# A change to a kernel

A Trainium2 kernel in raw Bass for eight cores. Each change is traced through the code before it is run; then its result is given, and at the end why.

## The inputs

The reference program's inputs, by name, type and shape, before any split over the cores:

~~~text
L0_attn_x: float32 [2, 2048, 256]
L0_attn_wq: float32 [256, 256]
L0_attn_bq: float32 [256]
L0_attn_wu: float32 [256, 256]
L0_attn_bu: float32 [256]
L0_ffn_ln_gamma: float32 [256]
L0_ffn_ln_beta: float32 [256]
L0_ffn_fc1_q: int32 [256, 1024]
L0_ffn_fc1_scales: float32 [2, 1024]
L0_ffn_fc1_bias: float32 [1024]
L0_ffn_fc2_q: int32 [1024, 256]
L0_ffn_fc2_scales: float32 [8, 256]
L0_ffn_fc2_bias: float32 [256]
~~~

## The kernel

This version passes the check below. Parts that the changes do not touch are left out, as marked.

~~~python
from contextlib import ExitStack
import numpy as np
import concourse.bass as bass
import concourse.mybir as mybir
F32 = mybir.dt.float32
F32R = mybir.dt.float32r
I32 = mybir.dt.int32
ALU = mybir.AluOpType
ACT = mybir.ActivationFunctionType
AX = mybir.AxisListType
NCORES = 8
P = 128
EMB = 256
HD = 16
CH = EMB // HD
ROWS = 512
GROUPS = ROWS // P
EH = EMB // P
PLACES = CH // EH
F = 1024
FC = F // P
# ... lines 22 to 27 left out
QT = 512
QS = P * CH // QT
VW = 32
# ... lines 31 to 38 stand in the diff
HALVES = 2 * CHUNKS
NEWTON = 3
FC1_UNITS = [("fc1", f, k) for f in range(FC) for k in range(EH)]
FC2_UNITS = [("fc2", h, f) for h in range(EH) for f in range(FC)]
UNITS = [("keys", 1), ("keys", 2), ("turn_h", 0), ("turn_h", 1), ("turn_q", 0), ("turn_q", 1), ("keys", 3)]\
    + FC1_UNITS[:3] + [("tops",)] + FC1_UNITS[3:] + [("turn_x", 0), ("turn_x", 1)] + FC2_UNITS
# ... lines 45 to 55 left out
    places, unit, projected = {}, 0, 0
    for i, (halves, before, chunks, behind) in enumerate(STEPS):
# ... lines 58 to 75 left out
WEIGHED_BEFORE = {n: chunks.start for halves, _, chunks, _ in STEPS for n in halves}
for n in range(RING, HALVES):
    assert (n - RING) // 2 < WEIGHED_BEFORE[n]
def build_program():
    nc = bass.Bass("TRN2", target_bir_lowering=False, num_devices=NCORES)
# ... lines 81 to 94 stand in the diff
            return ctx.enter_context(nc.sbuf_tensor(name, shape, dt))
        def sem(name):
            return ctx.enter_context(nc.semaphore(name))
        with ExitStack() as early:
            w1_again = early.enter_context(nc.sbuf_tensor("w1_again", [P, EH * F], I32))
            w2_again = early.enter_context(nc.sbuf_tensor("w2_again", [P, FC * EMB], I32))
            w_lo = early.enter_context(nc.sbuf_tensor("w_lo", [P, FC * EMB], F32R))
            w1_int = early.enter_context(nc.sbuf_tensor("w1_int", [P, EH * F], I32))
            w2_int = early.enter_context(nc.sbuf_tensor("w2_int", [P, FC * EMB], I32))
            key_rows = early.enter_context(nc.sbuf_tensor("key_rows", [P, CH, 2 * COPIES, 2, HD], F32R))
            query_rows = early.enter_context(nc.sbuf_tensor("query_rows", [P, CH, 2, 2, HD], F32R))
            q0_hi = early.enter_context(nc.sbuf_tensor("q0_hi", [P, CH, HD], F32R))
            q0_lo = early.enter_context(nc.sbuf_tensor("q0_lo", [P, CH, HD], F32R))
        ring = sb("ring", [P, RING, 2 * QT])
        y_hi = sb("y_hi", [P, FC, ROWS], F32R)
        y_lo = sb("y_lo", [P, FC, ROWS], F32R)
        keys = sb("keys", [P, GROUPS, CH, P], F32R)
# ... lines 112 to 118 stand in the diff
        hT = sb("hT", [P, EH, ROWS])
        hT_hi = sb("hT_hi", [P, EH, ROWS], F32R)
        hT_lo = sb("hT_lo", [P, EH, ROWS], F32R)
        wq_sb = sb("wq_sb", [P, EH, EMB])
        wu_sb = sb("wu_sb", [P, EH, EMB])
# ... lines 124 to 129 stand in the diff
        own_diag = sb("own_diag", [P, LATER, P])
        q_sq = sb("q_sq", [P, GROUPS, EMB])
        y_tanh_sb = sb("y_tanh_sb", [P, 2, ROWS])
        y_sb = sb("y_sb", [P, 2, ROWS])
        y_pre = sb("y_pre", [P, 3, ROWS])
        u = sb("u", [P, EH, ROWS])
# ... lines 136 to 138 left out
        ones = sb("ones", [P, P])
# ... lines 140 to 142 left out
        ln_mv = sb("ln_mv", [P, GROUPS, 2])
        ln_half = sb("ln_half", [P, 2 * GROUPS])
        ln_rstd = sb("ln_rstd", [P, 2 * GROUPS])
# ... lines 146 to 156 left out
        res = sb("res", [P, 2, EH, P])
        acc_T = sb("acc_T", [P, QT])
        attn = sb("attn", [P, EH, P])
# ... lines 160 to 166 stand in the diff
        half_max = q_hi[:, 0, 0, :].bitcast(F32).rearrange("p (t h) -> p t h", h=2)
        row_max = q_hi[:, 0, 1, 0:CHUNKS].bitcast(F32)
# ... lines 169 to 171 left out
        gate = hn[:, :, :].rearrange("p g e -> p (g e)").rearrange("p (h n) -> p h n", h=EH)
        gate_den = q_sq[:, :, :].rearrange("p g e -> p (g e)").rearrange("p (h n) -> p h n", h=EH)
        at = 0
# ... lines 175 to 178 left out
        bq_c, bu_c, gamma_c, beta_c, b2_c = (column(EH) for _ in range(5))
# ... lines 180 to 182 left out
        scores_ps = ctx.enter_context(nc.psum_tensor("scores", [P, SCORE_SLOTS * 2 * QT], F32))
        accs_ps = ctx.enter_context(nc.psum_tensor("accs", [P, 2 * QT], F32))
# ... lines 185 to 192 stand in the diff
        bq_loaded = sem("bq_loaded")
        ident_ready = sem("ident_ready")
        ones_ready = sem("ones_ready")
        ones_r_ready = sem("ones_r_ready")
        value_ones_ready = sem("value_ones_ready")
        x0_cols_loaded = sem("x0_cols_loaded")
# ... lines 199 to 204 stand in the diff
        first_centred = sem("first_centred")
        centred = sem("centred")
        ln_step = [sem("ln_first_step"), sem("ln_rest_step")]
        xn_ready = sem("xn_ready")
        hn_ready = sem("hn_ready")
        q_rows_ready = sem("q_rows_ready")
        q0_hi_ready = sem("q0_hi_ready")
        q0_lo_ready = sem("q0_lo_ready")
        key_hi_spread = [sem("key_hi_first_spread"), sem("key_hi_rest_spread")]
        key_lo_spread = [sem("key_lo_first_spread"), sem("key_lo_rest_spread")]
        query_hi_spread = sem("query_hi_spread")
# ... lines 216 to 222 stand in the diff
        stacked = [None] + [sem(f"stacked{g}") for g in range(1, GROUPS)]
        q_sq_ready = sem("q_sq_ready")
        values_ready = sem("values_ready")
# ... lines 226 to 271 left out
        def rows_of(g):
            return slice(g * P, (g + 1) * P)
# ... lines 274 to 281 left out
        def s_place(g, h):
            return acc_ps[g % 2][:, h * P:(h + 1) * P] if g < GROUPS - 1 else bank[h][:, 0:P]
# ... lines 284 to 290 stand in the diff
        def spread_queries(part, half):
            return query_rows[:, half * CH // 2:(half + 1) * CH // 2, part, :, :]
        def row_part(part, which):
            n = which.stop - which.start
# ... lines 295 to 304 stand in the diff
            sp.dma_start(wu_sb[:, :, :], wu_t).then_inc(late_loaded, 16)
            def stack(g, part, key_place, query_place):
                flat = part[:, g - 1, :, :].bitcast(F32)
                for copy in range(COPIES):
                    for place in key_place:
                        start = copy * K_ROWS + place * HD
# ... lines 311 to 317 left out
            for g in range(1, GROUPS):
                sp.wait_ge(q_hi_ready, 1 if g < LATER else 2)
                stack(g, q_hi, (0, 2), (0, 1))
                sp.wait_ge(q_lo_ready, 1 if g < LATER else 2)
                stack(g, q_lo, (1, 3), (2, 3))
            def store(again):
                for g in range(GROUPS):
                    if g < GROUPS - 1:
                        sp.wait_ge(res_ready, again * (GROUPS - 1) + g + 1)
                    else:
                        sp.wait_ge(last_res_ready, EH * (again + 1))
# ... lines 329 to 339 left out
            with sp.If(is_wide):
                sp.dma_start(w1_again[:, :], fc1_q).then_inc(w_loaded[0], 16)
                sp.dma_start(w2_again[:, :], fc2_q).then_inc(w_loaded[1], 16)
                sp.wait_ge(neg_ready, 2)
# ... lines 344 to 346 left out
                for b in range(2):
                    sp.wait_ge(stored[b], 2 * 16 * GROUPS // 2)
        @block.gpsimd
        def _(pool):
            pool.memset(ones[:, :], 1.0).then_inc(ones_ready, 1)
# ... lines 352 to 356 left out
            pool.memset(values[:, :, :, HD:VW], 1.0).then_inc(value_ones_ready, 1)
            pool.wait_ge(ones_ready, 1)
            pool.tensor_scalar(ones_r[:, :], ones[0:2, :], 1.0, 0.0, ALU.mult, ALU.add).then_inc(ones_r_ready, 1)
            def square(g):
                pool.wait_ge(values_ready, g + 1)
                pool.tensor_tensor(q_sq[:, g, :].rearrange("p (c d) -> p c d", d=HD), values[:, g, :, 0:HD],
                                   values[:, g, :, 0:HD], ALU.mult).then_inc(q_sq_ready, 1)
            def round_weights(n):
                pool.wait_ge(w_loaded[n], 16)
                pool.tensor_scalar((w1_hi, w2_hi)[n][:, :], (w1_int, w2_int)[n][:, :], -128.0, 1.0,
                                   ALU.add, ALU.mult).then_inc(w_hi_ready, 1)
            pool.wait_ge(q0_hi_ready, 1)
            for half in range(2):
                pool.tensor_scalar(spread_queries(0, half), q0_hi[:, half * CH // 2:(half + 1) * CH // 2, :].bitcast(F32).unsqueeze(2)
                                   .to_broadcast([P, CH // 2, 2, HD]), 1.0, 0.0, ALU.mult, ALU.add).then_inc(query_hi_spread, 1)
            pool.wait_ge(own_diag_ready, 1)
# ... lines 373 to 384 stand in the diff
                                 q_rows[:, g, :].rearrange("p (h d c) -> p h c d", h=EH, d=HD)).then_inc(values_ready, 1)
                square(g)
            for h in range(EH):
                pool.wait_ge(side_free, side_count(0, ("turn_h", h)))
                pool.tensor_scalar(hT_hi[:, h, :], hT[:, h, :], 1.0, 0.0, ALU.mult, ALU.add).then_inc(hT_hi_ready, 1)
# ... lines 390 to 396 stand in the diff
                    n = again * FC + f
                    pool.wait_ge(y_ready, n + 1)
                    pool.tensor_scalar(y_hi[:, f, :], y[f % 2], 1.0, 0.0, ALU.mult, ALU.add).then_inc(y_hi_ready, 1)
                    pool.wait_ge(y_hi_ready, n + 1)
                    pool.tensor_tensor(y_lo[:, f, :], y[f % 2], y_hi[:, f, :].bitcast(F32), ALU.subtract)\
# ... lines 402 to 410 left out
            def finish(again):
                for g in range(GROUPS - 1):
# ... lines 413 to 415 left out
                        pool.wait_ge(stored[g % 2], 16 * (again * 2 + g // 2))
# ... lines 417 to 423 stand in the diff
            pool.wait_ge(x_cols_loaded, 16)
# ... lines 425 to 428 left out
            with pool.If(is_wide):
                feed_forward(1)
                pool.wait_ge(gate_ready, 2 * GROUPS)
# ... lines 432 to 445 stand in the diff
            act.activation(q_sq[:, 0, :].rearrange("p (c d) -> p c d", d=HD), values[:, 0, :, 0:HD], ACT.Square)\
                .then_inc(q_sq_ready, 1)
            act.wait_ge(q0_lo_ready, 1)
            for half in range(2):
                act.activation(spread_queries(1, half), q0_lo[:, half * CH // 2:(half + 1) * CH // 2, :].bitcast(F32).unsqueeze(2)
# ... lines 451 to 459 stand in the diff
                if n >= 2:
# ... lines 461 to 489 left out
        @block.vector
        def _(dve):
            by_place = "p (h d c) -> p c h d"
            rows_by_place = "p (c h) d -> p c h d"
            def inverse_deviation(step, count, first, last):
                part = slice(first, last)
                dve.wait_ge(step, count)
                dve.tensor_scalar(ln_rstd[:, part].bitcast(I32), ln_half[:, part].bitcast(I32), 1, None,
                                  ALU.logical_shift_right).then_inc(step, 1)
                yield
                dve.wait_ge(step, count + 1)
                dve.tensor_scalar(ln_rstd[:, part].bitcast(I32), ln_rstd[:, part].bitcast(I32), -1.0,
                                  RSQRT_GUESS, ALU.mult, ALU.add).then_inc(step, 1)
                yield
                count += 2
                for _ in range(NEWTON):
                    dve.wait_ge(step, count)
                    if last - first == 1:
                        dve.scalar_tensor_tensor(out=ln_tmp[:, part], in0=ln_rstd[:, part], scalar=ln_half[:, part],
                                                 in1=ln_rstd[:, part], op0=ALU.mult, op1=ALU.mult).then_inc(step, 1)
                        yield
                        count += 1
                    else:
                        dve.tensor_tensor(ln_tmp[:, part], ln_rstd[:, part], ln_rstd[:, part], ALU.mult).then_inc(step, 1)
                        yield
                        dve.wait_ge(step, count + 1)
                        dve.tensor_tensor(ln_tmp[:, part], ln_tmp[:, part], ln_half[:, part], ALU.mult).then_inc(step, 1)
                        yield
                        count += 2
                    dve.wait_ge(step, count)
                    dve.scalar_tensor_tensor(out=ln_rstd[:, part], in0=ln_tmp[:, part], scalar=1.5,
                                             in1=ln_rstd[:, part], op0=ALU.add, op1=ALU.mult).then_inc(step, 1)
                    yield
# ... lines 523 to 537 stand in the diff
                dve.wait_ge(x_loaded[0], 16)
                dve.bn_stats(stats[:, 0, :], x_in[:, 0, :]).then_inc(step, 1)
                dve.wait_ge(step, 1)
                dve.bn_aggr(ln_mv[:, 0, :], stats[:, 0, :]).then_inc(step, 1)
                dve.wait_ge(step, 2)
                dve.tensor_scalar(ln_half[:, 0:1], ln_mv[:, 0, 1:2], EPS, -0.5, ALU.add, ALU.mult).then_inc(step, 1)
                for _ in inverse_deviation(step, 3, 0, 1):
# ... lines 545 to 552 stand in the diff
                    dve.wait_ge(step, g)
# ... lines 554 to 559 stand in the diff
                dve.wait_ge(raw_saved, 1)
                for g in range(1, 3):
                    centre(g, q_rows[:, g, :])
                    yield
                dve.tensor_scalar(ln_half[:, 1:GROUPS], ln_mv[:, 1:GROUPS, 1], EPS, -0.5, ALU.add, ALU.mult).then_inc(step, 1)
                yield
                dve.tensor_scalar(ln_half[:, GROUPS:2 * GROUPS], ln_mv[:, :, 1], -0.5 * (1.0 + EPS), -0.5 * EPS * EPS,
                                  ALU.mult, ALU.add).then_inc(step, 1)
                yield
                yield from inverse_deviation(step, 2 * LATER + 2, 1, 2 * GROUPS)
                dve.wait_ge(step, 2 * LATER + 2 + 2 + 3 * NEWTON)
                for g in range(1, GROUPS):
# ... lines 572 to 577 stand in the diff
                dve.tensor_reduce(length2[:, g, :], q_sq[:, g, :].rearrange("p (c d) -> p c d", d=HD), AX.X, ALU.add)\
                    .then_inc(length2_ready, 1)
            def own_tops(first, last):
                dve.wait_ge(length2_ready, last)
                dve.tensor_reduce(own_top[:, first:last], length2[:, first:last, :], AX.X, ALU.max).then_inc(own_top_ready, 1)
                dve.wait_ge(own_top_ready, min(first, 1) + 1)
# ... lines 584 to 586 left out
            def head_shifts(first, last, source):
                dve.tensor_reduce(head_top[:, first:last], source.rearrange("p (g n) -> p g n", n=P), AX.X, ALU.max)\
                    .then_inc(head_top_ready, 1)
                dve.wait_ge(head_top_ready, min(first, 1) + 1)
                dve.tensor_scalar(shift[:, first:last], head_top[:, first:last], -SCALE, None, ALU.mult)\
# ... lines 592 to 603 stand in the diff
            dve.wait_ge(values_ready, 1)
            dve.tensor_tensor(q0_lo[:, :, :], values[:, 0, :, 0:HD], q0_hi[:, :, :].bitcast(F32), ALU.subtract)\
                .then_inc(q0_lo_ready, 1)
# ... lines 607 to 610 left out
            own_tops(0, 1)
            dve.wait_ge(key_bank_turned, 1)
# ... lines 613 to 622 stand in the diff
            def save_keys0(i):
                dve.wait_ge(side_in_psum, side_count(0, ("keys", i)))
# ... lines 625 to 628 left out
            def split_q(i):
                unit, first, last = ("turn_q", i), (0, 2)[i], (2, 3)[i]
                part = bank_of(0, unit)[:, 0:(last - first) * EMB].rearrange("p (g h n) -> p g h n", h=EH, n=P)
                dve.wait_ge(side_in_psum, side_count(0, unit))
                dve.tensor_copy(q_hi[:, first:last, :, :], part).then_inc(q_hi_ready, 1)
# ... lines 634 to 638 left out
            def halve_scales():
                dve.wait_ge(cols_loaded, 16)
                dve.tensor_scalar(b2_half[:, :], b2_c, 0.5, None, ALU.mult).then_inc(halves_ready, 1)
                dve.tensor_scalar(s2_quarter[:, :, :].rearrange("p h f -> p (h f)"), s2_c, 0.25, None, ALU.mult)\
                    .then_inc(halves_ready, 1)
            def turn_x(h):
# ... lines 645 to 647 left out
                dve.tensor_scalar(x_half[:, h, :], bank_of(0, unit), b2_half[:, h:h + 1], None, ALU.add).then_inc(side_free, 1)
            def turn_h(h):
                unit = ("turn_h", h)
                dve.wait_ge(side_in_psum, side_count(0, unit))
                dve.tensor_scalar(hT[:, h, :], bank_of(0, unit), gamma_c[:, h:h + 1], beta_c[:, h:h + 1],
                                  ALU.mult, ALU.add).then_inc(side_free, 1)
# ... lines 654 to 689 left out
            def normalise(again, g):
# ... lines 691 to 705 left out
                for k in range(EH):
                    mine = slice(k * blocks, (k + 1) * blocks)
                    dve.wait_ge(rden_ready, EH * n + k + 1)
                    dve.tensor_tensor(attn[:, k, :].rearrange("p (s m d) -> p s m d", m=2, d=HD),
                                      tokens[:, mine, 0:HD].rearrange("p (m s) d -> p s m d", m=2),
                                      rden[:, mine].rearrange("p (m s) -> p s m", m=2).unsqueeze(3)
                                      .to_broadcast([P, blocks // 2, 2, HD]), ALU.mult).then_inc(attn_ready, 1)
                if n:
                    dve.wait_ge(s_in_psum, EH * n)
                for k in range(EH):
                    dve.wait_ge(attn_ready, EH * n + k + 1)
                    dve.transpose(attn_T[:, k, :], attn[:, k, :]).then_inc(attn_T_ready, 1)
            def save_s(again, g):
# ... lines 719 to 726 left out
                for h in range(EH):
                    dve.wait_ge(s_in_psum, EH * n + h + 1)
                    s_part, bias = s_place(g, h), bu_c[:, h:h + 1]
                    if g < GROUPS - 1:
                        dve.tensor_scalar(s_cols[:, g, h, :], s_part, bias, None, ALU.add).then_inc(s_saved, 1)
                    else:
                        dve.scalar_tensor_tensor(out=s_cols[:, g, h, :], in0=s_part, scalar=bias, in1=gate[:, h, rows_of(g)],
                                                 op0=ALU.add, op1=ALU.mult).then_inc(s_saved, 1)
# ... lines 735 to 741 stand in the diff
                    dve.wait_ge(w_hi_ready, part + 1)
                    dve.tensor_reduce(w_top[:, part:part + 1], (w1_hi, w2_hi)[part][:, :].bitcast(F32), AX.X, ALU.max,
# ... lines 744 to 748 left out
                dve.tensor_scalar(excess[:, 0:2], w_top[:, :], 1.0 / EXACT_INTEGER, None, ALU.mult).then_inc(excess_ready, 1)
# ... lines 750 to 753 left out
            def side(unit):
# ... lines 755 to 772 left out
                if unit in FC1_UNITS[EH + 1::EH]:
                    hidden(0, which[0] - 1)
# ... lines 775 to 783 stand in the diff
                    own_tops(1, GROUPS)
                if unit == ("fc2", 1, 0):
# ... lines 786 to 811 left out
            dve.tensor_reduce(excess_all[:, :], acc_ps[0][0:1, 0:P], AX.X, ALU.max).then_inc(excess_ready, 1)
# ... lines 813 to 817 left out
            with dve.If(is_wide):
# ... lines 819 to 844 left out
                dve.tensor_scalar(neg_hi[:, :], score_ps[2][0:CHUNKS, 0:P], -1.0, None, ALU.mult).then_inc(neg_ready, 1)
                dve.tensor_scalar(neg[:, :], score_ps[2][0:CHUNKS, 0:P], -1.0, None, ALU.mult).then_inc(row_max_turned, 1)
                dve.wait_ge(row_max_turned, 2)
                dve.wait_ge(neg_ready, 1)
                dve.tensor_tensor(neg_lo[:, :], neg[:, :], neg_hi[:, :].bitcast(F32), ALU.subtract).then_inc(neg_ready, 1)
# ... lines 850 to 853 left out
        def _(pe):
            def turn_q(g, place):
                for h in range(EH):
                    mm = pe.transpose(place[:, h * P:(h + 1) * P], q_rows[:, g, h * P:(h + 1) * P], ident[:, :])
                return mm
            def keep_warm(place, times):
                for _ in range(times):
                    pe.matmul(place[:, 0:P], ones[:, :], ones[:, :], start=True, stop=True)
            def turn_queries0(i):
                for c in range(4 * i, 4 * i + 4):
                    mm = pe.transpose(query_bank[i][:, (c % 4) * P:(c % 4 + 1) * P], query_rows[:, 2 * c:2 * c + 2, :, :, :]
                                      .bitcast(F32).rearrange("p c l r d -> p (c l r d)"), ident[:, :])
                mm.then_inc(query_bank_turned, 1)
            def turn_keys0(i):
                for t in range(4 * i, 4 * i + 4):
                    mm = pe.transpose(key_bank[i][:, (t % 4) * P:(t % 4 + 1) * P], key_rows[:, t, :, :, :].bitcast(F32)
                                      .rearrange("p r l d -> p (r l d)"), ident[:, :])
                return mm
            def head_tops(first, last, place):
                mm = pe.matmul(place, ones[:, :], own_diag[:, 0:last - first, :].rearrange("p g n -> p (g n)"),
                               start=True, stop=True)
# ... lines 875 to 892 stand in the diff
            pe.wait_ge(ident_ready, 2)
# ... lines 894 to 900 left out
            head_tops(0, 1, top0_ps).then_inc(tops_in_psum, 1)
# ... lines 902 to 904 left out
            def side(again, unit):
                n = INDEX[unit]
                place = acc_ps[1 if again else (HEAD_OF_SIDE[n] + 1) % 2]
                done = side_count(again, unit)
# ... lines 909 to 914 left out
                def side_is_free():
                    if done > 1:
                        pe.wait_ge(side_free, done - 1)
# ... lines 918 to 923 left out
                if kind == "keys":
# ... lines 925 to 929 left out
                    mm = turn_keys0(which[0])
                elif kind == "turn_q":
# ... lines 932 to 934 left out
                    for i, g in enumerate(groups):
                        mm = turn_q(g, place[:, i * EMB:(i + 1) * EMB])
                elif kind in ("turn_h", "turn_x"):
# ... lines 938 to 940 left out
                    for g in range(GROUPS):
                        mm = pe.transpose(place[:, g * P:(g + 1) * P], rows[:, g, h * P:(h + 1) * P], ident[:, :])
                elif kind == "tops":
                    pe.wait_ge(own_diag_ready, GROUPS)
                    side_is_free()
                    mm = head_tops(1, GROUPS, place[:, 0:LATER * P])
                elif kind == "fc1":
# ... lines 948 to 953 left out
                    for i, (w, lo) in enumerate(zip(w1, parts)):
                        mm = pe.matmul(place, w[:, k * F + f * P:k * F + (f + 1) * P], (hT_hi, hT_lo)[lo][:, k, :],
                                       start=(i == 0), stop=(i == len(parts) - 1))
                else:
# ... lines 958 to 963 left out
                    for i, (w, lo) in enumerate(zip(w2, parts)):
                        mm = pe.matmul(place, w[:, f * EMB + h * P:f * EMB + (h + 1) * P], (y_hi, y_lo)[lo][:, f, :],
                                       start=(i == 0), stop=(i == len(parts) - 1))
                mm.then_inc(side_in_psum, 1)
            def score(target, t, h, shifted):
                g, c = divmod(t, CH)
                for b in range(COPIES):
                    half = slice(b * K_ROWS, (b + 1) * K_ROWS)
                    mm = pe.matmul(target[:, b * QT:(b + 1) * QT], keys[half, g, c, :],
                                   queries[half, g, 4 * h:4 * h + 4, :].rearrange("p c n -> p (c n)"),
                                   start=True, stop=not shifted)
                if shifted:
                    for b in range(COPIES):
                        mm = pe.matmul(target[:, b * QT:(b + 1) * QT], ones_r[:, :], shift_rows(g)[:, b, 4 * h:4 * h + 4, :],
                                       start=False, stop=True)
                return mm
            def score_half(again, n):
                t, h = divmod(n, 2)
                g, c = divmod(t, CH)
                if not again and g == 0:
# ... lines 984 to 990 stand in the diff
                    pe.wait_ge(stacked[g], 16 * STACKS)
                if n >= SCORE_SLOTS:
                    pe.wait_ge(exped, again * HALVES + n - SCORE_SLOTS + 1)
                score(score_ps[n % SCORE_SLOTS], t, h, again).then_inc(scored, 1)
            def weigh(again, t):
                g, c = divmod(t, CH)
                if c == 0:
                    if not again:
                        pe.wait_ge(values_ready, g + 1)
                        if g == 0:
                            pe.wait_ge(value_ones_ready, 1)
                            pe.wait_ge(raw_saved, 1)
# ... lines 1003 to 1007 left out
                for q in range(QS):
                    mm = pe.matmul(acc_ps[g % 2][q * VW:(q + 1) * VW, :], values[:, g, c, :],
                                   ring[:, (2 * t + q // 2) % RING, q % 2 * QT:(q % 2 + 1) * QT], start=(c == 0), stop=(c == CH - 1),
                                   skip_group_check=True)
                if c == CH - 1:
                    mm.then_inc(pv_done, 1)
            def project(again, g):
                pe.wait_ge(late_loaded, 16)
                n = group_count(again, g)
                if g < GROUPS - 1:
# ... lines 1018 to 1020 left out
                    for h in range(EH):
                        for k in range(EH):
                            mm = pe.matmul(s_place(g, h), wu_sb[:, k, h * P:(h + 1) * P], attn_T[:, k, :],
                                           start=(k == 0), stop=(k == EH - 1))
                    mm.then_inc(s_in_psum, EH)
                else:
                    for k in range(EH):
                        pe.wait_ge(attn_T_ready, EH * n + k + 1)
                        for h in range(EH):
                            mm = pe.matmul(s_place(g, h), wu_sb[:, k, h * P:(h + 1) * P], attn_T[:, k, :],
                                           start=(k == 0), stop=(k == EH - 1))
                            if k == EH - 1:
                                mm.then_inc(s_in_psum, 1)
# ... lines 1034 to 1039 left out
                        side(again, what)
            def attention(again):
# ... lines 1042 to 1047 stand in the diff
                    side_at(again, i, True)
                if not again:
                    pe.wait_ge(side_free, SIDE)
# ... lines 1051 to 1057 stand in the diff
            is_wide = pe.value_load(wide[0:1, 0:1])
            with pe.If(is_wide):
                pe.wait_ge(s_saved, EH * GROUPS)
                pe.wait_ge(w_lo_ready, 1)
                for unit in FC1_UNITS:
# ... lines 1063 to 1066 left out
                for t in range(CHUNKS):
                    for h in range(2):
                        if t:
                            pe.wait_ge(rowmax_reduced, 2 * t + h - 1)
                        score(score_ps[h], t, h, False).then_inc(rowmax_scored, 1)
                pe.wait_ge(row_max_ready, 1)
                pe.transpose(score_ps[2][0:CHUNKS, 0:P], row_max[:, :], ident[:, :]).then_inc(row_max_turned, 1)
# ... lines 1074 to 1078 left out
def kernel(L0_attn_x, L0_attn_wq, L0_attn_bq, L0_attn_wu, L0_attn_bu, L0_ffn_ln_gamma, L0_ffn_ln_beta,
# ... lines 1080 to 1083 left out
    def by_place(a):
        a = np.asarray(a)
        return a.reshape(a.shape[:-1] + (EH, PLACES, HD)).swapaxes(-1, -2).reshape(a.shape)
    shape = L0_attn_x.shape
    x = np.asarray(L0_attn_x).reshape(NCORES, ROWS, EMB)
    wq_t = by_place(np.asarray(L0_attn_wq).T).reshape(EH, P, EMB).transpose(1, 0, 2)
    wu_t = np.asarray(L0_attn_wu).T.reshape(EH, 2, EH, 2, HD, EMB).transpose(1, 0, 3, 4, 2, 5).reshape(P, EH, EMB)
    fc1_q = np.asarray(L0_ffn_fc1_q).reshape(EH, P, F).transpose(1, 0, 2).reshape(P, EH * F)
    fc2_q = np.asarray(L0_ffn_fc2_q).reshape(FC, P, EMB).transpose(1, 0, 2).reshape(P, FC * EMB)
    s1 = np.asarray(L0_ffn_fc1_scales).reshape(EH, FC, P).transpose(2, 1, 0).reshape(P, FC * EH)
    s2 = np.asarray(L0_ffn_fc2_scales).reshape(FC, EH, P).transpose(2, 1, 0).reshape(P, EH * FC)
# ... lines 1095 to 1106 stand in the diff
    return np.ascontiguousarray(np.concatenate(rows, axis=0).reshape(shape))
~~~

## The check

Each version is built for the chip and then run in the instruction-level simulator with its race detector on. The run must end, and the outputs must be finite and agree with the reference within bounds. A version can fail by a data race, a semaphore race, a deadlock, NaN or inf, wrong values, a read of memory that it has not written, or a refusal by the build. The simulator fills memory that was never written with NaN and refuses most reads of bytes that still belong to an earlier tile. The race detector takes semaphore waits and drains, with what follows from them, as order. Queue order serves between TensorE's matmuls and transposes, except in the row-tile case below; on another engine it does not order a compute instruction's write after an earlier compute instruction's read, whatever the distance. It also counts as data races, when nothing orders them, two engines on one PSUM bank and 32-partition quadrant, reads included; two matmuls from different row tiles of one tiling mode into one bank and quadrant; and two Pool instructions in which different Q7 cores both read or both write the same 16 partitions, the cores being counted from each operand's start partition. A wait on an engine's compute instruction covers its earlier compute instructions. Most reads of SBUF or PSUM bytes last written under another tensor's name are refused, padding included.

## Change 1, to the kernel above

~~~diff
--- before.py
+++ after.py
@@ -31,8 +31,8 @@
 K_ROWS = 4 * HD
 COPIES = P // K_ROWS
 LATER = GROUPS - 1
-WARM = (9, 18)
-REST_STEPS = (2, 7)
+WARM = (8, 7, 18)
+REST_STEPS = (22, 7)
 RING = 6
 SCORE_SLOTS = 3
 CHUNKS = GROUPS * CH
@@ -81,14 +81,14 @@
     def dram(name, shape, dt=F32, kind="ExternalInput"):
         return nc.dram_tensor(name, shape, dt, kind=kind).ap()
     n_columns = 5 * EH + FC + FC * EH + EH * FC
-    x_rows = dram("x_rows", [GROUPS, P, EMB])
-    x_cols = dram("x_cols", [EH, P, ROWS])
+    x_rows = dram("x_rows", [P, GROUPS, EMB])
+    x_cols = dram("x_cols", [P, GROUPS, EH * P])
     wq_t = dram("wq_t", [P, EH, EMB])
     wu_t = dram("wu_t", [P, EH, EMB])
     fc1_q = dram("fc1_q", [P, EH * F], I32)
     fc2_q = dram("fc2_q", [P, FC * EMB], I32)
     columns = dram("columns", [P, n_columns])
-    bq_rows = dram("bq_rows", [P, EMB])
+    bq_row = dram("bq_row", [1, EMB])
     out_cols = dram("out_cols", [EH, P, ROWS], kind="ExternalOutput")
     with ExitStack() as ctx:
         def sb(name, shape, dt=F32):
@@ -112,7 +112,7 @@
         queries = sb("queries", [P, GROUPS, PLACES, P], F32R)
         values = sb("values", [P, GROUPS, CH, VW])
         x_in = sb("x_in", [P, GROUPS, EMB])
-        xT = sb("xT", [P, EH, ROWS])
+        xT = sb("xT", [P, GROUPS, EH, P])
         xn = sb("xn", [P, GROUPS, EMB])
         hn = sb("hn", [P, GROUPS, EMB])
         x_half = sb("x_half", [P, EH, ROWS])
@@ -124,6 +124,7 @@
         w1_hi = sb("w1_hi", [P, EH * F], F32R)
         w2_hi = sb("w2_hi", [P, FC * EMB], F32R)
         cols = sb("cols", [P, n_columns])
+        bq_sb = sb("bq_sb", [1, EMB])
         q_hi = sb("q_hi", [P, LATER, EH, P], F32R)
         q_lo = sb("q_lo", [P, LATER, EH, P], F32R)
         q_rows = sb("q_rows", [P, GROUPS, EMB])
@@ -160,7 +161,7 @@
         attn_T = sb("attn_T", [P, EH, P])
         minus_ones = attn[:, 0, :]
         minus_w_sum = acc_T[:, 0:EMB]
-        bq_bc = attn_T[:, :, :].rearrange("p h n -> p (h n)")
+        bq_bc = acc_T[:, EMB:2 * EMB]
         y_tanh = [y_tanh_sb[:, b, :] for b in range(2)]
         y = [y_sb[:, b, :] for b in range(2)]
         s_cols = hT[:, :, :].rearrange("p h n -> p (h n)").rearrange("p (g h n) -> p g h n", h=EH, n=P)
@@ -185,8 +186,8 @@
         score_ps = [scores_ps[:, i * 2 * QT:(i + 1) * 2 * QT] for i in range(SCORE_SLOTS)]
         acc_ps = [accs_ps[:, 0:QT], accs_ps[:, QT:2 * QT]]
         bank = [scores_ps[:, i * QT:(i + 1) * QT] for i in range(2 * SCORE_SLOTS)]
-        x_loaded = [sem(f"x_loaded{g}") for g in range(GROUPS)]
-        wq_loaded = [sem(f"wq_loaded{k}") for k in range(EH)]
+        x_loaded = [sem("x_first_loaded"), sem("x_rest_loaded")]
+        wq_loaded = sem("wq_loaded")
         cols_loaded = sem("cols_loaded")
         w_loaded = [sem("w1_loaded"), sem("w2_loaded")]
         late_loaded = sem("late_loaded")
@@ -199,6 +200,7 @@
         x_cols_loaded = sem("x_cols_loaded")
         minus_ones_ready = sem("minus_ones_ready")
         w_sum_in_psum = sem("w_sum_in_psum")
+        bq_in_psum = sem("bq_in_psum")
         w_sum_saved = sem("w_sum_saved")
         raw_in_psum = sem("raw_in_psum")
         raw_saved = sem("raw_saved")
@@ -216,7 +218,7 @@
         query_lo_spread = sem("query_lo_spread")
         query_bank_turned = sem("query_bank_turned")
         key_bank_turned = sem("key_bank_turned")
-        queries0_ready = [sem("queries0_first_ready"), sem("queries0_rest_ready")]
+        queries0_ready = sem("queries0_ready")
         keys0_ready = sem("keys0_ready")
         q_hi_ready = sem("q_hi_ready")
         q_lo_ready = sem("q_lo_ready")
@@ -284,7 +286,7 @@
         query_bank = [bank[4], bank[5]]
         key_bank = [bank[2], acc_ps[1], acc_ps[1], acc_ps[1]]
         raw_ps = [bank[0][:, 0:EMB], acc_ps[0][:, 0:EMB], acc_ps[0][:, EMB:2 * EMB], acc_ps[1][:, 0:EMB]]
-        w_sum_ps, top0_ps = bank[1][:, 0:EMB], bank[3][:, 0:P]
+        w_sum_ps, bq_ps, top0_ps = bank[1][:, 0:EMB], bank[1][:, EMB:2 * EMB], bank[3][:, 0:P]
         FIRST_KEYS, REST_KEYS = slice(0, 4), slice(4, CH)
         def spread_keys(part, which):
             return key_rows[:, which, :, part, :]
@@ -295,10 +297,10 @@
             return (q0_hi, q0_lo)[part][:, which, :].bitcast(F32).unsqueeze(2).to_broadcast([P, n, 2 * COPIES, HD])
         @block.sync
         def _(sp):
-            sp.dma_start(x_in[:, 0, :], x_rows[0]).then_inc(x_loaded[0], 16)
-            sp.dma_start(wq_sb[:, 0, :], wq_t[:, 0, :]).then_inc(wq_loaded[0], 16)
-            for g in range(1, GROUPS):
-                sp.dma_start(x_in[:, g, :], x_rows[g]).then_inc(x_loaded[g], 16)
+            sp.dma_start(x_in[:, 0, :], x_rows[:, 0, :]).then_inc(x_loaded[0], 16)
+            sp.dma_start(wq_sb[:, :, :], wq_t).then_inc(wq_loaded, 16)
+            sp.dma_start(x_in[:, 1:GROUPS, :], x_rows[:, 1:GROUPS, :]).then_inc(x_loaded[1], 16)
+            sp.wait_ge(x_loaded[1], 16)
             sp.dma_start(cols[:, :], columns).then_inc(cols_loaded, 16)
             sp.dma_start(w1_int[:, :], fc1_q).then_inc(w_loaded[0], 16)
             sp.dma_start(w2_int[:, :], fc2_q).then_inc(w_loaded[1], 16)
@@ -373,12 +375,6 @@
             pool.tensor_scalar(spread_keys(0, REST_KEYS), row_part(0, REST_KEYS), 1.0, 0.0, ALU.mult, ALU.add)\
                 .then_inc(key_hi_spread[1], 1)
             round_weights(0)
-            def normalise_rows(dst, first, done):
-                for g in range(GROUPS):
-                    pool.tensor_scalar(dst[:, g, :], x_in[:, g, :], ln_mv[:, g, 0:1], ln_rstd[:, first + g:first + g + 1],
-                                       ALU.subtract, ALU.mult).then_inc(done, 1)
-            pool.wait_ge(ln_step[1], 2 * LATER + 2 + 2 + 3 * NEWTON)
-            normalise_rows(hn, GROUPS, hn_ready)
             for g in range(1, GROUPS):
                 pool.wait_ge(q_rows_ready, g)
                 pool.tensor_copy(values[:, g, :, 0:HD].rearrange("p (c h) d -> p h c d", h=EH),
@@ -390,7 +386,6 @@
                 pool.wait_ge(hT_hi_ready, h + 1)
                 pool.tensor_tensor(hT_lo[:, h, :], hT[:, h, :], hT_hi[:, h, :].bitcast(F32), ALU.subtract)\
                     .then_inc(hT_lo_ready, 1)
-            normalise_rows(xn, 0, xn_ready)
             round_weights(1)
             def feed_forward(again):
                 for f in range(FC):
@@ -417,7 +412,7 @@
                     pool.tensor_tensor(res[:, g % 2, :, :], s_cols[:, g, :, :], gate[:, :, rows_of(g)], ALU.mult)\
                         .then_inc(gated, 1)
                     pool.wait_ge(gated, again * (GROUPS - 1) + g + 1)
-                    pool.tensor_tensor(res[:, g % 2, :, :], res[:, g % 2, :, :], xT[:, :, rows_of(g)], ALU.add)\
+                    pool.tensor_tensor(res[:, g % 2, :, :], res[:, g % 2, :, :], xT[:, g, :, :], ALU.add)\
                         .then_inc(res_ready, 1)
             feed_forward(0)
             pool.wait_ge(gate_ready, GROUPS)
@@ -432,14 +427,13 @@
                 finish(1)
         @block.scalar
         def _(act):
-            act.dma_start(xT[:, :, rows_of(0)], x_cols[:, :, rows_of(0)].rearrange("h p n -> p h n")).then_inc(x0_cols_loaded, 16)
-            act.dma_start(wq_sb[:, 1, :], wq_t[:, 1, :]).then_inc(wq_loaded[1], 16)
-            act.dma_start(xT[:, :, P:ROWS], x_cols[:, :, P:ROWS].rearrange("h p n -> p h n")).then_inc(x_cols_loaded, 16)
-            act.dma_start(bq_bc, bq_rows).then_inc(bq_loaded, 16)
+            act.dma_start(xT[:, 0, :, :].rearrange("p h n -> p (h n)"), x_cols[:, 0, :]).then_inc(x0_cols_loaded, 16)
+            act.dma_start(bq_sb[:, :], bq_row).then_inc(bq_loaded, 16)
+            act.dma_start(xT[:, 1:GROUPS, :, :].rearrange("p g h n -> p g (h n)"), x_cols[:, 1:GROUPS, :]).then_inc(x_cols_loaded, 16)
             act.wait_ge(ones_ready, 1)
             act.activation(warm_exp[:, :], ones[:, 0:1], ACT.Exp)
-            act.wait_ge(w_sum_in_psum, 1)
-            act.activation(minus_w_sum, w_sum_ps, ACT.Copy).then_inc(w_sum_saved, 1)
+            act.wait_ge(bq_in_psum, 1)
+            act.activation(acc_T[:, :], bank[1], ACT.Copy).then_inc(w_sum_saved, 1)
             act.wait_ge(q0_hi_ready, 1)
             act.activation(spread_keys(0, FIRST_KEYS), row_part(0, FIRST_KEYS), ACT.Copy).then_inc(key_hi_spread[0], 1)
             act.wait_ge(values_ready, 1)
@@ -451,9 +445,10 @@
                                .to_broadcast([P, CH // 2, 2, HD]), ACT.Copy).then_inc(query_lo_spread, 1)
             act.wait_ge(raw_in_psum, 3)
             act.activation(q_rows[:, 1:3, :].rearrange("p g e -> p (g e)"), acc_ps[0], ACT.Copy).then_inc(raw_saved, 1)
-            act.wait_ge(query_bank_turned, 1)
-            act.activation(queries[:, 0, 0:4, :].rearrange("p c n -> p (c n)"), query_bank[0], ACT.Copy)\
-                .then_inc(queries0_ready[0], 1)
+            for i in range(2):
+                act.wait_ge(query_bank_turned, i + 1)
+                act.activation(queries[:, 0, i * 4:(i + 1) * 4, :].rearrange("p c n -> p (c n)"), query_bank[i], ACT.Copy)\
+                    .then_inc(queries0_ready, 1)
             def tanh(again, f):
                 n = again * FC + f
                 act.wait_ge(side_free, side_count(again, ("fc1", f, EH - 1)))
@@ -523,15 +518,15 @@
                     count += 1
             def centre_first():
                 dve.wait_ge(raw_in_psum, 1)
-                dve.wait_ge(w_sum_saved, 1)
-                dve.scalar_tensor_tensor(out=raw_ps[0], in0=minus_w_sum, scalar=ln_mv[:, 0, 0:1], in1=raw_ps[0],
+                dve.wait_ge(w_sum_in_psum, 1)
+                dve.scalar_tensor_tensor(out=raw_ps[0], in0=w_sum_ps, scalar=ln_mv[:, 0, 0:1], in1=raw_ps[0],
                                          op0=ALU.mult, op1=ALU.add).then_inc(first_centred, 1)
             def centre(g, raw):
                 dve.scalar_tensor_tensor(out=q_rows[:, g, :], in0=minus_w_sum, scalar=ln_mv[:, g, 0:1], in1=raw,
                                          op0=ALU.mult, op1=ALU.add).then_inc(centred, 1)
             def scaled(out, layout):
                 return dve.scalar_tensor_tensor(out=out, in0=raw_ps[0].rearrange(layout, h=EH, d=HD),
-                                                scalar=ln_rstd[:, 0:1], in1=bq_bc.rearrange(layout, h=EH, d=HD),
+                                                scalar=ln_rstd[:, 0:1], in1=bq_ps.rearrange(layout, h=EH, d=HD),
                                                 op0=ALU.mult, op1=ALU.add)
             def first_norm():
                 step = ln_step[0]
@@ -545,8 +540,8 @@
                     pass
             def rest_norm():
                 step = ln_step[1]
+                dve.wait_ge(x_loaded[1], 16)
                 for g in range(1, GROUPS):
-                    dve.wait_ge(x_loaded[g], 16)
                     dve.bn_stats(stats[:, g, :], x_in[:, g, :]).then_inc(step, 1)
                     yield
                 for g in range(1, GROUPS):
@@ -554,6 +549,7 @@
                     dve.bn_aggr(ln_mv[:, g, :], stats[:, g, :]).then_inc(step, 1)
                     yield
                 dve.wait_ge(step, 2 * LATER)
+                dve.wait_ge(w_sum_saved, 1)
                 dve.wait_ge(raw_in_psum, GROUPS)
                 centre(3, raw_ps[3])
                 yield
@@ -572,6 +568,13 @@
                     dve.wait_ge(centred, LATER)
                     dve.scalar_tensor_tensor(out=q_rows[:, g, :], in0=q_rows[:, g, :], scalar=ln_rstd[:, g:g + 1], in1=bq_bc,
                                              op0=ALU.mult, op1=ALU.add).then_inc(q_rows_ready, 1)
+                    yield
+                yield from normalise_rows(hn, GROUPS, hn_ready)
+                yield from normalise_rows(xn, 0, xn_ready)
+            def normalise_rows(dst, first, done):
+                for g in range(GROUPS):
+                    dve.tensor_scalar(dst[:, g, :], x_in[:, g, :], ln_mv[:, g, 0:1], ln_rstd[:, first + g:first + g + 1],
+                                      ALU.subtract, ALU.mult).then_inc(done, 1)
                     yield
             def lengths(g):
                 dve.wait_ge(q_sq_ready, g + 1)
@@ -592,12 +595,10 @@
                     .then_inc(shift_ready, 1)
             first_norm()
             rest = rest_norm()
-            for _ in range(REST_STEPS[0]):
-                next(rest)
             centre_first()
             dve.wait_ge(first_centred, 1)
             dve.wait_ge(ln_step[0], 3 + 2 + 2 * NEWTON)
-            dve.wait_ge(bq_loaded, 16)
+            dve.wait_ge(bq_in_psum, 1)
             scaled(q0_hi[:, :, :].rearrange(rows_by_place, h=EH), by_place).then_inc(q0_hi_ready, 1)
             scaled(values[:, 0, :, 0:HD].rearrange(rows_by_place, h=EH), by_place).then_inc(values_ready, 1)
             dve.wait_ge(q0_hi_ready, 1)
@@ -613,10 +614,8 @@
             dve.tensor_copy(keys[:, 0, FIRST_KEYS, :].rearrange("p c n -> p (c n)"), key_bank[0]).then_inc(keys0_ready, 1)
             dve.wait_ge(tops_in_psum, 1)
             head_shifts(0, 1, top0_ps)
-            dve.wait_ge(query_bank_turned, 2)
-            dve.tensor_copy(queries[:, 0, 4:8, :].rearrange("p c n -> p (c n)"), query_bank[1]).then_inc(queries0_ready[1], 1)
             dve.tensor_copy(spread_keys(1, REST_KEYS), row_part(1, REST_KEYS)).then_inc(key_lo_spread[1], 1)
-            for _ in range(REST_STEPS[1]):
+            for _ in range(REST_STEPS[0]):
                 next(rest)
             def bank_of(again, unit):
                 return acc_ps[1 if again else (HEAD_OF_SIDE[INDEX[unit]] + 1) % 2]
@@ -735,7 +734,7 @@
                 if g == GROUPS - 1:
                     for h in range(EH):
                         dve.wait_ge(s_saved, EH * n + h + 1)
-                        dve.tensor_tensor(res[:, g % 2, h, :], s_cols[:, g, h, :], xT[:, h, rows_of(g)], ALU.add)\
+                        dve.tensor_tensor(res[:, g % 2, h, :], s_cols[:, g, h, :], xT[:, g, h, :], ALU.add)\
                             .then_inc(last_res_ready, 1)
             def excesses(part):
                 if part < 2:
@@ -775,9 +774,11 @@
                 if unit == ("fc2", 0, 1):
                     hidden(0, FC - 1)
                 if unit == ("keys", 1):
-                    for _ in rest:
-                        pass
+                    for _ in range(REST_STEPS[1]):
+                        next(rest)
                     halve_scales()
+                if unit in FC1_UNITS:
+                    next(rest, None)
                 if unit == ("turn_q", 1):
                     for q in range(1, GROUPS):
                         lengths(q)
@@ -875,18 +876,19 @@
                 return mm
             def raw(g):
                 for k in range(EH):
-                    if g == 0:
-                        pe.wait_ge(wq_loaded[k], 16)
-                    mm = pe.matmul(raw_ps[g], xT[:, k, rows_of(g)], wq_sb[:, k, :], start=(k == 0), stop=(k == EH - 1))
+                    mm = pe.matmul(raw_ps[g], xT[:, g, k, :], wq_sb[:, k, :], start=(k == 0), stop=(k == EH - 1))
                 mm.then_inc(raw_in_psum, 1)
             pe.wait_ge(ones_ready, 1)
             keep_warm(bank[4], WARM[0])
             pe.wait_ge(minus_ones_ready, 1)
             pe.wait_ge(x0_cols_loaded, 16)
+            pe.wait_ge(wq_loaded, 16)
             raw(0)
             for k in range(EH):
                 mm = pe.matmul(w_sum_ps, minus_ones, wq_sb[:, k, :], start=(k == 0), stop=(k == EH - 1))
             mm.then_inc(w_sum_in_psum, 1)
+            pe.wait_ge(bq_loaded, 16)
+            pe.matmul(bq_ps, ones[0:1, :], bq_sb[:, :], start=True, stop=True).then_inc(bq_in_psum, 1)
             pe.wait_ge(x_cols_loaded, 16)
             for g in range(1, GROUPS):
                 raw(g)
@@ -984,7 +986,7 @@
                     if c % 4 == 0 and h == 0:
                         pe.wait_ge(keys0_ready, c // 4 + 1)
                     if t == 0:
-                        pe.wait_ge(queries0_ready[h], 1)
+                        pe.wait_ge(queries0_ready, h + 1)
                     if n == 1:
                         pe.wait_ge(head_top_ready, 1)
                 elif not again and c == 0 and h == 0:
@@ -1042,6 +1044,9 @@
                 for i, (halves, _, chunks, _) in enumerate(STEPS):
                     for n in halves:
                         score_half(again, n)
+                        if n == SCORE_SLOTS - 1 and not again:
+                            pe.wait_ge(raw_saved, 1)
+                            keep_warm(acc_ps[0], WARM[1])
                     side_at(again, i, False)
                     for t in chunks:
                         weigh(again, t)
@@ -1051,7 +1056,7 @@
                     pe.wait_ge(s_saved, EH * (GROUPS - 1))
                     pe.wait_ge(excess_ready, 6)
                     pe.transpose(acc_ps[0][0:1, 0:P], excess_top[:, :], ident[:, :]).then_inc(check_in_psum, 1)
-                keep_warm(score_ps[2], WARM[1])
+                keep_warm(score_ps[2], WARM[2])
                 project(again, GROUPS - 1)
             attention(0)
             pe.wait_ge(wide_ready, 1)
@@ -1095,12 +1100,13 @@
     columns = np.concatenate([halves(by_place(L0_attn_bq)), halves(L0_attn_bu), halves(L0_ffn_ln_gamma),
                               halves(L0_ffn_ln_beta), halves(L0_ffn_fc2_bias), halves(L0_ffn_fc1_bias), s1, s2], axis=1)
     shared = {"wq_t": wq_t, "wu_t": wu_t, "fc1_q": fc1_q, "fc2_q": fc2_q, "columns": columns,
-              "bq_rows": np.broadcast_to(by_place(L0_attn_bq), (P, EMB))}
+              "bq_row": by_place(L0_attn_bq).reshape(1, EMB)}
     shared = {name: np.ascontiguousarray(a) for name, a in shared.items()}
     in_maps = []
     for core in range(NCORES):
-        in_maps.append({"x_rows": np.ascontiguousarray(x[core].reshape(GROUPS, P, EMB)),
-                        "x_cols": np.ascontiguousarray(x[core].T.reshape(EH, P, ROWS)), **shared})
+        in_maps.append({"x_rows": np.ascontiguousarray(x[core].reshape(GROUPS, P, EMB).swapaxes(0, 1)),
+                        "x_cols": np.ascontiguousarray(x[core].T.reshape(EH, P, GROUPS, P).transpose(1, 2, 0, 3)
+                                                     .reshape(P, GROUPS, EH * P)), **shared})
     nc = build_program()
     done = run_bass_kernel_spmd(nc, in_maps, core_ids=list(range(NCORES)))
     rows = [done.results[core]["out_cols"].reshape(EMB, ROWS).T for core in range(NCORES)]
~~~

### Trace

1. The diff, in order.
- Constants: `WARM` becomes (8, 7, 18) and `REST_STEPS` (22, 7).
- DRAM layouts: `x_rows` [P, GROUPS, EMB], `x_cols` [P, GROUPS, EH*P], `bq_row` [1, EMB].
- SBUF: `xT` is [P, GROUPS, EH, P]; `bq_sb` [1, 256] is new; `bq_bc` moves from `attn_T` to `acc_T[:, 256:512]`.
- Semaphores: `x_loaded` has two entries; `wq_loaded` and `queries0_ready` become single; `bq_in_psum` is new.
- PSUM: `bq_ps` is `bank[1][:, 256:512]`, beside `w_sum_ps` in `bank[1][:, 0:256]`.
- SP and ACT loads are merged; SP gains a wait on `x_loaded[1]`.
- Pool loses `normalise_rows`; DVE gets it inside `rest_norm`.
- ACT copies all of `bank[1]` into `acc_T` and copies both halves of `queries` group 0.
- DVE: `centre_first` reads `w_sum_ps`, `scaled` reads `bq_ps`; the steps of `rest` move.
- - PE: a bias matmul and a `keep_warm` into `acc_ps[0]` are added.
- Host: arrays are rearranged to match.

2. Loads. `x_in[:, 1:GROUPS, :]` takes `x_rows[:, 1:GROUPS, :]`, [128, 3, 256] on both sides. The xT load for group 0 is [128, 256] from `x_cols[:, 0, :]`. On the host, `x[core].T.reshape(2, 128, 4, 128).transpose(1, 2, 0, 3)` gives [p, g, h, n], which `xT[:, g, k, :]` reads. Each completion semaphore of these changed loads counts one DMA, so 16 means landed. `rest_norm` waits `x_loaded[1]` before any group 1 to 3 statistics. This closes.

3. Do the step counts of `rest` fit? Three `bn_stats` and three `bn_aggr` give 6; centring groups 3, 1 and 2 gives 9; two `ln_half` writes give 11. `inverse_deviation` over columns 1 to 8 has width 7, so it yields 2 + 3*3 = 11, giving 22. The first call therefore stops at the last Newton step. The next 7 are three `q_rows` and four `hn`. Four `xn` steps remain, taken by `next(rest, None)` during the 16 FC1 units. All four precede `turn_x`. The semaphore wait `2 * LATER + 2 + 2 + 3 * NEWTON` = 19 precedes the `q_rows` step and so also covers the reads of `ln_rstd` by `hn` and `xn`. The counts fit.

4. Does the longer run of `rest` deadlock? It waits `w_sum_saved`, `raw_in_psum` 4 and `raw_saved`. ACT gives `w_sum_saved` after `bq_in_psum`, and `raw_saved` after DVE work that precedes these steps. PE gives `raw_in_psum` after loads only. No printed cycle appears. ACT's query copies follow `raw_saved` in its queue, and PE's score 0 waits `queries0_ready` 1, score 1 waits 2; both come from ACT.

5. `keep_warm(acc_ps[0], WARM[1])`: does it hit a live reader? Groups 1 and 2 of the raw projection lie in `acc_ps[0]`, read by ACT only, and `pe.wait_ge(raw_saved, 1)` precedes the matmuls. The later `weigh` writes with `start=(c == 0)` from PE itself; TensorE completes matmuls in program order. This closes.

6. The bias matmul: `pe.matmul(bq_ps, ones[0:1, :], bq_sb[:, :], start=True, stop=True)`. K is 1, M 128, N 256, and `bq_sb` is filled by the DMA behind `bq_loaded`. Its `start` clears written bits over bank 1, but the sum in columns 0:256 is already complete and its data stays. The values are right. It writes bank 1 in all four quadrants.

7. Who reads bank 1 at that time? The old code had ACT alone reading `w_sum_ps`, and DVE taking the SBUF copy after `w_sum_saved`. Now `centre_first` has `dve.wait_ge(raw_in_psum, 1)` and `dve.wait_ge(w_sum_in_psum, 1)`, then `in0=w_sum_ps`. PE raises `w_sum_in_psum` on the second sum matmul, then waits only `bq_loaded` and issues the bias matmul into the same bank. Does anything make PE wait for DVE? Between the two PE matmuls only `pe.wait_ge(bq_loaded, 16)` stands, a DMA count. Does anything make DVE wait for the bias? `dve.wait_ge(bq_in_psum, 1)` stands after `centre_first`, not before. So a DVE read of bank 1 columns 0:256 and a PE write of columns 256:512 are unordered. Disjoint columns do not help: the Trainium skill's page on PSUM says any two engines on the same bank and quadrant collide whatever the address. The check counts this as a data race.

8. A second pair. ACT waits `bq_in_psum` 1 and reads `bank[1]` entire into `acc_T`. DVE waits the same `bq_in_psum` 1 and runs `scaled` twice with `in1=bq_ps`. Could another wait order them? DVE first waits `w_sum_saved` inside `rest_norm`, which now starts after `first_norm`, `centre_first` and both `scaled` calls, since the early `REST_STEPS[0]` loop is gone. ACT's first wait on DVE output, `q0_hi_ready`, stands after its copy. So ACT and DVE read bank 1 unordered, on all partitions; reads are included in the rule. `centre_first` against the ACT copy is also unordered.

9. Operand legality. `centre_first` takes two tensor inputs from PSUM, `w_sum_ps` and `raw_ps[0]`; `scaled` takes `raw_ps[0]` and `bq_ps`. The Trainium skill's page on PSUM says a VectorE instruction may take at most one, and that the second is read as zeros without an error. On that account the chip would give wrong queries. The page names no refusal by the build for it, so a refusal remains possible but unsupported, and whether the simulator models the zeros is unknown.

10. Remaining places. `acc_T[:, :]` is [128, 512] and `bank[1]` is [128, 512], so `minus_w_sum` and `bq_bc` are both written by one ACT instruction before `w_sum_saved`, which DVE waits before its centring of groups 1 to 3. The SBUF growth is 1 KiB for `bq_sb`; no other new tensor is added. The later writer of `acc_T` lies in left-out lines; the verdict does not rest on it.

11. Weighing. Steps 7 and 8 give accesses to one PSUM bank by two engines with no ordering wait in either direction, on every schedule as far as the detector's order goes. They occur early, before any output is compared. The two PSUM operands could instead stop the build or spoil values, but no error is documented for them. The forecast is a data race on bank 1.

Verdict before the run: it fails with a data race (chance of passing: 7 in 100).

### Result

The version was refused by the build.

~~~text
AssertionError: scalar_tensor_tensor: in0 and in1 cannot both be in PSUM; an instruction reads at most one non-scalar input from PSUM (copy one to SBUF first)
  line 1110, in kernel: nc = build_program()
  line 485, in build_program: @block.vector
  line 598, in _: centre_first()
  line 522, in centre_first: dve.scalar_tensor_tensor(out=raw_ps[0], in0=w_sum_ps, scalar=ln_mv[:, 0, 0:1], in1=raw_ps[0],
~~~

## Trying a fix

Step 9 found it: at line 522 `w_sum_ps` and `raw_ps[0]` are both PSUM. `scaled` repeats the slip with `bq_ps`. Both need the SBUF copy in `acc_T` after `w_sum_saved`, which also ends the bank 1 races of steps 7 and 8.

~~~diff
--- before.py
+++ after.py
@@ -519,6 +519,6 @@
             def centre_first():
                 dve.wait_ge(raw_in_psum, 1)
-                dve.wait_ge(w_sum_in_psum, 1)
-                dve.scalar_tensor_tensor(out=raw_ps[0], in0=w_sum_ps, scalar=ln_mv[:, 0, 0:1], in1=raw_ps[0],
+                dve.wait_ge(w_sum_saved, 1)
+                dve.scalar_tensor_tensor(out=raw_ps[0], in0=minus_w_sum, scalar=ln_mv[:, 0, 0:1], in1=raw_ps[0],
                                          op0=ALU.mult, op1=ALU.add).then_inc(first_centred, 1)
             def centre(g, raw):
@@ -527,5 +527,5 @@
             def scaled(out, layout):
                 return dve.scalar_tensor_tensor(out=out, in0=raw_ps[0].rearrange(layout, h=EH, d=HD),
-                                                scalar=ln_rstd[:, 0:1], in1=bq_ps.rearrange(layout, h=EH, d=HD),
+                                                scalar=ln_rstd[:, 0:1], in1=bq_bc.rearrange(layout, h=EH, d=HD),
                                                 op0=ALU.mult, op1=ALU.add)
             def first_norm():
~~~

Each patched instruction keeps one PSUM input, `raw_ps[0]`. Bank 1 is then read only by the ACT copy, which waits `bq_in_psum` after both PE results, and DVE waits `w_sum_saved` for the copy. That copy needs nothing from DVE, so no cycle arises. The remaining risk is a hidden fault in left-out lines: the later writer of `acc_T`, or the moved steps of `rest`. The printed counts fit, so a pass is likely. Chance of passing: 83 in 100.

The patched version passed the check.

The run confirms that both PSUM pairs are gone and reports no race; the patched version was not run on a chip. The patch cures the fault and gives up DVE's direct reads of `w_sum_ps` and `bq_ps`. `dve.wait_ge(bq_in_psum, 1)` is now redundant. "Bank 1 is then read only by the ACT copy" holds before `score_ps[0]` reuses it; "needs nothing from DVE" rests on the unprinted source of `minus_ones_ready`.

## Why change 1 failed

A VectorE instruction may take at most one tensor input from PSUM. The Trainium skill's page on PSUM gives this limit, and the builder enforces it while it traces the instruction, so nothing was run. A pointer scalar such as `ln_mv[:, 0, 0:1]` does not count. Before the change `minus_w_sum` and `bq_bc` were SBUF tensors, which left `raw_ps[0]` as the one PSUM input of each instruction.

On a chip. The build refuses this version, so no program exists and nothing reaches a chip.

The trace in hindsight. Step 9 found both instructions and the rule, then set them aside: "a refusal remains possible but unsupported". Step 11 ranked the bank race above them. That assumed that the builder does not enforce a written operand rule. The check says that each version is built and then run, so a build check on operands precedes any race. Step 11's "on every schedule" was beside the point, since no schedule came about.

The races of steps 7 and 8 follow from the printed waits, but no run showed them. The patched version has neither: DVE no longer reads `w_sum_ps` or `bq_ps`, and the ACT copy waits for the bias matmul. The counts 22, 7 and 19 in step 3 hold. Step 4's "after loads only" is too strong: before `raw(0)` PE also waits `ones_ready` and `minus_ones_ready`. The result does not turn on it.

To carry over. When a change feeds a VectorE instruction straight from PSUM instead of from an SBUF copy, count its PSUM tensor inputs: more than one breaks the rule, and a build check on operands comes before any race the run could show.
